# A change to a kernel

A Trainium2 kernel in raw Bass. Each change is traced through the code before it is run; then its result is given, and at the end why.

## The inputs

From the reference program:

~~~python
kernel_name = 'mk_adaln_d1_jaxref_r8_571bf2'
~~~

The reference program's inputs, by name, type and shape:

~~~text
L0_attn_X: float32 [4, 256, 256]
L0_attn_W_in: float32 [768, 256]
L0_attn_b_in: float32 [768]
L0_attn_W_out: float32 [256, 256]
L0_attn_b_out: float32 [256]
L0_ffn_router_w: float32 [8, 256]
L0_ffn_Wg: float32 [8, 704, 256]
L0_ffn_Wu: float32 [8, 704, 256]
L0_ffn_Wd: float32 [8, 256, 704]
L0_c: float32 [4, 256]
L0_wmod: float32 [256, 1536]
~~~

## The kernel

This version passes the check below. Parts that the changes do not touch are left out, as marked.

~~~python
from contextlib import ExitStack
import numpy as np
import concourse.bass as bass
from concourse import mybir
ALU = mybir.AluOpType
ACT = mybir.ActivationFunctionType
AX = mybir.AxisListType
F32 = mybir.dt.float32
U32 = mybir.dt.uint32
I32 = mybir.dt.int32
P = 128
B, S, D = 4, 256, 256
E, F = 8, 704
TOKENS = B * S
TT = TOKENS // P
TB = S // P
DC = D // P
# ... lines 18 to 21 left out
ROW = D + 4
# ... lines 23 to 29 left out
MODS = 6
SHIFT_A, SCALE_A, GATE_A, SHIFT_B, SCALE_B, GATE_B = range(MODS)
# ... lines 32 to 38 left out
C_ID, C_TRI, C_ONE = 0, P, 2 * P
# ... lines 40 to 43 left out
C_COLS = C_TOKEN + 2 * TT
R_C, R_BIN, R_BOUT, R_ROUTER = 0, B * DC, B * DC + 6, B * DC + 8
R_ALL = R_ROUTER + E * DC
T_BOUT = R_BOUT - R_BIN
def shape_constants():
    keep = np.zeros((P, C_COLS), np.float32)
# ... lines 50 to 71 left out
def layer(nc, X, W_in, b_in, W_out, b_out, router_w, Wg, Wu, Wd, cond, wmod,
          keep_d, swap_d, rot_feature_d, rot_token_d, out):
    ctx = ExitStack()
    with ctx:
        def sb(name, cols, dt=F32, parts=P):
            return ctx.enter_context(nc.sbuf_tensor(name, [parts, cols], dt))
# ... lines 78 to 82 left out
        bank = [ctx.enter_context(nc.psum_tensor(f"bank{i}", [P, 512], F32)) for i in range(8)]
# ... lines 84 to 87 left out
        rows1 = sb("rows1", TT * ROW)
        rows2 = sb("rows2", TT * ROW)
        gate_b = sb("gate_b", B * D)
        keep = sb("keep", C_COLS)
# ... lines 92 to 101 left out
        stats = sb("stats", TT * 6)
        mean_var = sb("mean_var", TT * 2)
        var_eps = sb("var_eps", TT)
        rstd = sb("rstd", TT)
        stats2 = sb("stats2", TT * 6)
        mean_var2 = sb("mean_var2", TT * 2)
        var_eps2 = sb("var_eps2", TT)
        rstd2 = sb("rstd2", TT)
        ksq = sb("ksq", TT)
        ksq_max = sb("ksq_max", TT)
# ... lines 112 to 118 stand in the diff
            def take(n):
                at[0] += n
                return buf[:, at[0] - n:at[0]]
# ... lines 122 to 130 stand in the diff
        rot_token = early2(4 * P)
        late1, late2 = under(W1, 6 * W1_EXP), under(W2, 6 * W2_EXP)
        hT = late1(DC * TOKENS)
        mod_b = late1(B * 2 * D)
        wA = late1(2 * DC * D)
        w_outT = late1(DC * D)
        kv = late2(2 * TB * 2 * D)
        rot_feature = late2(2 * S)
        sink = late2(D)
        ksw = late2(D)
# ... lines 141 to 148 stand in the diff
        y_sb = [staged[1][:, D + F + r * D:D + F + (r + 1) * D] for r in range(2)]
        act = staged[2][:, 0:F]
        actT = staged[2][:, F:F + FC * P]
        dest = [sb(f"dest{r}", 1, U32) for r in range(2)]
# ... lines 153 to 161 stand in the diff
        til = sb("til", 24 * E)
        tile_e = sb("tile_e", 24)
        tile_ei = sb("tile_ei", 24, I32)
        slot_i = [sb(f"slot_i{k}", TT, U32) for k in range(2)]
        def v3(ap, a):
            return ap.rearrange("p (a b) -> p a b", a=a)
        def turned(k):
            return keep[:, C_ID:C_ID + P] if k == P else keep[0:k, C_ID:C_ID + k]
# ... lines 170 to 172 left out
        def kv_b(b):
            return kv[:, (b % 2) * TB * 2 * D:(b % 2 + 1) * TB * 2 * D]
        def kv_at(b, t):
            return kv_b(b)[:, t * 2 * D:(t + 1) * 2 * D]
        def kvp_col(b, t, dc):
            return (b * TB + t) * D + dc * P
# ... lines 179 to 187 stand in the diff
        x_in = [sem(f"x_in{b}") for b in range(B)]
        staged_in = [sem(f"staged_in{r}") for r in range(STAGED)]
        xs_in = [sem(f"xs_in{r}") for r in range(4)]
        y_out = [sem(f"y_out{r}") for r in range(2)]
        wmod_in = [sem(f"wmod_in{n}") for n in range(3)]
        part_in = [sem(f"part_in{b}") for b in range(B)]
# ... lines 194 to 201 stand in the diff
        route_last = route_mid + ROUTE_GROUPS
        def by_act(g):
            return g % 2 == 0 or route_first <= g < route_last
        def wait_turned(eng, upto):
            eng.wait_ge(s["turn_act"], sum(by_act(g) for g in range(upto)))
            eng.wait_ge(s["turn_dve"], sum(not by_act(g) for g in range(upto)))
        def wait_out(eng, g):
            n = sum(by_act(h) == by_act(g) for h in range(g + 1))
            eng.wait_ge(s["turn_act" if by_act(g) else "turn_dve"], n)
        def step_groups(k):
            at = FIRST + sum(STEP_GROUPS[:k])
            return range(at, at + STEP_GROUPS[k])
        def matrix_place(e, m):
            return (3 * e + m) % STAGED, (3 * e + m) // STAGED
        def last_group(q):
# ... lines 217 to 227 stand in the diff
        def group_moves(g):
            if g < 3:
                return [(0, 512, P, v3(w_inT, DC)[:, :, 2 * g * P:2 * g * P + 2 * P], DC)]
            if g == 3:
                return [(0, 256, P, v3(w_inT, DC)[:, :, 6 * P:7 * P], DC)]
            if g == 4:
                return [(0, 512, P, w_outT, None)]
            e, k = (g - FIRST) // GROUPS_E, (g - FIRST) % GROUPS_E
# ... lines 236 to 251 left out
        def at_step(k, off):
            b = k - off
            return [b] if 0 <= b < B else []
# ... lines 255 to 263 left out
        def _(sp):
            def load_x(b):
                sp.dma_start(v3(x[:, b * TB * D:(b + 1) * TB * D], TB),
                             X[b].rearrange("(t p) d -> p t d", p=P)).then_inc(x_in[b], 16)
            def load_wmod(n):
                sp.dma_start(v3(wmod_sb, DC)[:, :, 2 * n * D:2 * (n + 1) * D],
                             wmod.rearrange("(c p) n -> p c n", p=P)[:, :, 2 * n * D:2 * (n + 1) * D]
                             ).then_inc(wmod_in[n], 16)
            sp.dma_start(keep[:], keep_d).then_inc(s["const_in"], 16)
            load_wmod(0)
# ... lines 274 to 283 stand in the diff
                load_x(b)
            def load_matrix(q):
                e, m = divmod(q, 3)
                r = q % STAGED
                if q >= STAGED:
                    sp.wait_ge(s["turn_done"], last_group(q - STAGED) + 1)
                if m < 2:
                    W = (Wg, Wu)[m]
                    full = (FC - 1) * P
                    sp.dma_start(v3(staged[r][:, 0:(FC - 1) * D], FC - 1),
                                 W[e, 0:full].rearrange("(c p) d -> p c d", p=P)).then_inc(staged_in[r], 16)
                    sp.dma_start(staged[r][0:F_LAST, (FC - 1) * D:FC * D], W[e, full:F]).then_inc(staged_in[r], 16)
                else:
# ... lines 297 to 303 stand in the diff
            sp.wait_ge(s["modrow_out"], 16)
            for b in range(B):
                sp.dma_start(mod_b[:, b * 2 * D:(b + 1) * 2 * D],
                             modrow_d[b:b + 1, 0:2 * D].to_broadcast([P, 2 * D])).then_inc(s["modb_in"], 16)
                sp.dma_start(gate_b[:, b * D:(b + 1) * D],
                             modrow_d[b:b + 1, 2 * D:3 * D].to_broadcast([P, D])).then_inc(s["gateb_in"], 16)
            sp.wait_ge(s["empty_ok"], 2)
            sp.dma_start(slots_d.rearrange("(j p) n -> p j n", p=P),
                         empty[:].rearrange("p (a n) -> p a n", a=1).to_broadcast([P, SLOT_TILES, ROW])).then_inc(s["empty_out"], 16)
            for q in range(STAGED, 3 * E):
                load_matrix(q)
            sp.wait_ge(s["slots_out"], 16 * 2 * TT)
            sp.wait_ge(s["turn_done"], ALL_GROUPS)
            def load_slots(i, r):
                if not (isinstance(i, int) and i == 0):
                    sp.wait_ge(s["y_ok"], 4 * i + r - 3)
                sp.dma_start(xs[r], slots_d[bass.ds((4 * i + r) * P, P), :]).then_inc(xs_in[r], 16)
# ... lines 321 to 327 left out
            for r in range(2):
                sp.wait_ge(y_out[r], 16 * len(range(r, SLOT_TILES, 2)))
# ... lines 330 to 334 left out
            for b in range(B):
                sp.wait_ge(s["fin_ok"], b + 1)
# ... lines 337 to 340 left out
        def _(pe):
            def turn(g):
# ... lines 343 to 345 left out
                if g < 3:
                    for j in range(2):
                        for dc in range(DC):
                            ec = 2 * g + j
                            mm = pe.transpose(bk[:, (dc * 2 + j) * P:(dc * 2 + j + 1) * P],
                                              w_in_nat[:, ec * D + dc * P:ec * D + (dc + 1) * P], turned(P))
                elif g == 3:
                    for dc in range(DC):
                        mm = pe.matmul(bk[:, dc * P:(dc + 1) * P], w_in_nat[:, dc * P:(dc + 1) * P],
                                       swap[:], start=True, stop=True)
                elif g == 4:
                    for ec in range(DC):
                        for dc in range(DC):
                            mm = pe.transpose(bk[:, dc * D + ec * P:dc * D + (ec + 1) * P],
                                              w_out_nat[:, ec * D + dc * P:ec * D + (dc + 1) * P], turned(P))
                else:
                    e, k = (g - FIRST) // GROUPS_E, (g - FIRST) % GROUPS_E
                    if k < 6:
# ... lines 364 to 367 left out
                        for fc in (2 * n, 2 * n + 1):
                            rows = min(P, F - fc * P)
                            for kc in range(DC):
                                c = kc * PIECES[n] + (fc % 2) * P
                                mm = pe.transpose(bk[:, c:c + rows],
                                                  staged[r][0:rows, fc * D + kc * P:fc * D + (kc + 1) * P],
                                                  turned(rows))
                    else:
# ... lines 376 to 379 left out
                        for fc in (2 * n, 2 * n + 1):
                            rows = min(P, F - fc * P)
                            for hc in range(DC):
                                c = (fc % 2) * D + hc * P
                                mm = pe.transpose(bk[0:rows, c:c + P],
                                                  staged[r][:, hc * F + fc * P:hc * F + fc * P + rows], turned(P))
                mm.then_inc(s["turn_done"], 1)
            def mod_rows(n):
                pe.wait_ge(wmod_in[n], 16)
                for kc in range(DC):
                    mm = pe.matmul(bank[3 + n][0:B, :], condT[:, kc * B:(kc + 1) * B],
# ... lines 391 to 398 stand in the diff
            pe.wait_ge(s["const_in"], 16)
            pe.wait_ge(s["condsrc"], 16)
            pe.transpose(bank[2][:, 0:R_BIN], small_rows[0:R_BIN, :], turned(R_BIN)).then_inc(s["cond_done"], 1)
            pe.wait_ge(s["cond_ok"], 1)
            mod_rows(0)
            pe.wait_ge(s["smallsrc"], 16 * 4)
# ... lines 405 to 411 stand in the diff
                    pe.wait_ge(s["xn_ok"], b + 1)
                    if b:
                        pe.wait_ge(s["hT_ok"], DC * b)
                    else:
                        pe.wait_ge(s["smallT_ok"], 1)
# ... lines 417 to 423 stand in the diff
                    pe.wait_ge(s["small_in"], 16)
                    turn(3)
                    pe.wait_ge(s["modA_ok"], 1)
                    pe.matmul(bank[6][:, 3 * DC * B:3 * DC * B + 1], swap[:], smallT[:, 0:1],
                              start=True, stop=True).then_inc(s["bq_done"], 1)
                    mod_rows(1)
# ... lines 430 to 436 stand in the diff
                    pe.wait_ge(s["q1_ok"], min(k - 1, B))
                    if b:
                        pe.wait_ge(s["asum_ok"], b)
                    for dc in range(DC):
                        for t in range(TB):
                            mm = pe.matmul(bank[6][:, S + dc:S + dc + 1], kvp[:, kvp_col(b, t, dc):kvp_col(b, t, dc) + P],
                                           kinv[:, b * TB + t:b * TB + t + 1],
                                           start=(t == 0), stop=(t == TB - 1))
                    mm.then_inc(s["a_done"], 1)
                for b in at_step(k, 1):
# ... lines 447 to 453 stand in the diff
                            pe.wait_ge(s["kvsb_ok"], TB * (b - 1) + t + 1)
                        for dc in range(DC):
                            col = dc * TOKENS + b * S + t * P
                            mm = pe.matmul(bank[3 + t][:, :], hT[:, col:col + P],
                                           v3(w_inT, DC)[:, dc, D:3 * D], start=(dc == 0), stop=(dc == DC - 1))
                        mm.then_inc(s["kv_done"], 1)
# ... lines 460 to 464 left out
                    for bk, c, w0 in ((5, 0, 0), (5, S, 6 * P), (6, 0, P)):
                        for dc in range(DC):
                            mm = pe.matmul(bank[bk][:, c:c + S], v3(w_inT, DC)[:, dc, w0:w0 + P],
                                           hT[:, dc * TOKENS + b * S:dc * TOKENS + (b + 1) * S],
                                           start=(dc == 0), stop=(dc == DC - 1))
                    mm.then_inc(s["q_done"], 1)
                for b in at_step(k, 4):
# ... lines 472 to 475 left out
                    for ec in range(DC):
                        for dc in range(DC):
                            c = (b % 2) * DC * D + dc * D + ec * P
                            mm = pe.matmul(bank[7][:, ec * S:(ec + 1) * S], wA[:, c:c + P],
                                           qT[:, dc * TOKENS + b * S:dc * TOKENS + (b + 1) * S],
                                           start=(dc == 0), stop=(dc == DC - 1))
                    mm.then_inc(s["y_done"], 1)
                for b in at_step(k, 5):
# ... lines 484 to 488 left out
                    for t in range(TB):
                        for dc in range(DC):
                            mm = pe.transpose(bank[5][:, t * D + dc * P:t * D + (dc + 1) * P],
                                              hT[:, dc * TOKENS + b * S + t * P:dc * TOKENS + b * S + (t + 1) * P],
                                              turned(P))
                    mm.then_inc(s["tz_done"], 1)
                for b in at_step(k, 6):
                    pe.wait_ge(s["h2_ok"], b + 1)
                    if b:
                        pe.wait_ge(s["h2T_ok"], b)
                    for t in range(TB):
                        for dc in range(DC):
                            c = (b * TB + t) * ROW + dc * P
                            mm = pe.transpose(bank[2][:, dc * S + t * P:dc * S + (t + 1) * P],
                                              rows1[:, c:c + P], turned(P))
                    mm.then_inc(s["th_done"], 1)
                for b in at_step(k, 7):
                    pe.wait_ge(s["h2T_ok"], b + 1)
                    for t in range(TB):
                        for dc in range(DC):
                            mm = pe.matmul(bank[3][:, (b * TB + t) * E:(b * TB + t + 1) * E],
                                           h2T[:, dc * S + t * P:dc * S + (t + 1) * P],
                                           smallT_r[:, :, dc], start=(dc == 0), stop=(dc == DC - 1))
                    mm.then_inc(s["r_done"], 1)
                for g in step_groups(k):
# ... lines 514 to 528 stand in the diff
            def turn_slots(i, c):
                pe.wait_ge(xs_in[c % 4], 16 * (i + c // 4) + 16)
                for dc in range(DC):
                    mm = pe.transpose(bank[0][:, dc * P:(dc + 1) * P], xs[c % 4][:, dc * P:(dc + 1) * P], turned(P))
                mm.then_inc(s["xt_done"], 1)
            def gate_up(i, c):
                e = pe.value_load(tile_ei[0:1, bass.ds(4 * i + c, 1)], min_val=0, max_val=E - 1)
                pe.wait_ge(s["slotT_ok"], 4 * i + c + 1)
                for n, w in enumerate(PIECES):
                    for kc in range(DC):
                        mm = pe.matmul(bank[2 + n][:, 0:2 * w], slotT[:, kc * P:(kc + 1) * P],
                                       W1[:, bass.ds(e * W1_EXP + (kc * W1_COLS + 2 * PIECE * n), 2 * w)],
                                       start=(kc == 0), stop=(kc == DC - 1))
                    mm.then_inc(s["gu_done"], 1)
                return e
            def turn_act(i, c):
                pe.wait_ge(s["act_ok"], len(PIECES) * (4 * i + c + 1))
                for fc in range(FC):
                    rows = min(P, F - fc * P)
                    bk, col = (bank[5], fc * P) if fc < 4 else (bank[6], (fc - 4) * P)
                    mm = pe.transpose(bk[0:rows, col:col + P], act[:, fc * P:fc * P + rows], turned(P))
                    if fc == 3:
                        mm.then_inc(s["at_done"], 1)
                mm.then_inc(s["at_done"], 1)
            def down(i, c):
# ... lines 554 to 558 left out
                for fc in range(FC):
                    rows = min(P, F - fc * P)
                    mm = pe.matmul(bank[7][:, 0:D], actT[0:rows, fc * P:(fc + 1) * P],
# ... lines 562 to 566 left out
            pe.wait_ge(s["tile_ok"], 1)
# ... lines 568 to 577 left out
        def _(sc):
            sc.dma_start(small_rows[:], cond.rearrange("b (c p) -> (b c) p", p=P)).then_inc(s["condsrc"], 16)
            r0 = R_BOUT - R_BIN
            r1 = R_ROUTER - R_BIN
            sc.dma_start(rest_rows[0:r0, :], b_in.rearrange("(c p) -> c p", p=P)).then_inc(s["smallsrc"], 16)
            sc.dma_start(rest_rows[r0:r1, :], b_out.rearrange("(c p) -> c p", p=P)).then_inc(s["smallsrc"], 16)
            sc.dma_start(rest_rows[r1:, :], router_w.rearrange("e (c p) -> (e c) p", p=P)).then_inc(s["smallsrc"], 32)
            sc.dma_start(swap[:], swap_d).then_inc(s["small_in"], 16)
            sc.wait_ge(s["cond_done"], 1)
# ... lines 587 to 590 left out
            def turn_out(g):
                sc.wait_ge(s["turn_done"], g + 1)
                evacuate(copy, g).then_inc(s["turn_act"], 1)
            turn_out(0)
            for k in range(STEPS):
                for b in at_step(k, 0):
                    sc.wait_ge(s["t_done"], b + 1)
                    if b == 0:
                        sc.wait_ge(s["modA_ok"], 1)
                    for dc in range(DC):
                        sc.activation(hT[:, dc * TOKENS + b * S:dc * TOKENS + (b + 1) * S],
                                      bank[2][:, dc * S:(dc + 1) * S], ACT.Identity,
# ... lines 603 to 608 stand in the diff
                        sc.wait_ge(s["mod_ok"], 1)
                    for t in range(TB):
                        sc.wait_ge(s["kvsb_ok"], b * TB + t + 1)
                        if b or t:
                            sc.wait_ge(s["ksq_ok"], b * TB + t)
                        sc.activation(sink, kv_at(b, t)[:, 0:D], ACT.Square,
                                      accum_out=ksq[:, b * TB + t:b * TB + t + 1]).then_inc(s["ksq_ok"], 1)
                    sc.wait_ge(s["q_done"], b + 1)
                    sc.activation(qT[:, TOKENS + b * S:TOKENS + (b + 1) * S], bank[6][:, 0:S], ACT.Identity,
                                  bias=smallT[:, 1:2]).then_inc(s["q1_ok"], 1)
                    for dc in range(DC):
                        h = hT[:, dc * TOKENS + b * S:dc * TOKENS + (b + 1) * S]
                        sc.activation(h, h, ACT.Identity, scale=modcol(GATE_A, dc, b),
                                      bias=gate_bias[:, dc * B + b:dc * B + b + 1]).then_inc(s["hg_ok"], 1)
                for b in at_step(k, 6):
# ... lines 624 to 629 stand in the diff
                        sc.wait_ge(s["sub_ok"], 1)
                        sc.activation(rt[1][:], rt[0][:], ACT.Exp).then_inc(s["expo_ok"], 1)
                    if by_act(g):
                        wait_places(sc, g)
                        turn_out(g)
            for g in range(route_mid, ALL_GROUPS):
                if by_act(g):
                    wait_places(sc, g)
                    turn_out(g)
            def slots_out(i, c):
                sc.wait_ge(s["xt_done"], 4 * i + c + 1)
                sc.activation(slotT, bank[0][:, 0:D], ACT.Copy).then_inc(s["slotT_ok"], 1)
            def tile_step(i, c):
                for n, w in enumerate(PIECES):
                    sc.wait_ge(s["gu_done"], len(PIECES) * (4 * i + c) + n + 1)
                    sc.activation(sig[:, n * PIECE:n * PIECE + w], bank[2 + n][:, 0:w], ACT.Silu).then_inc(s["sig_ok"], 1)
                if not (isinstance(i, int) and c == SLOT_TILES - 1):
                    slots_out(i, c + 1)
                sc.wait_ge(s["at_done"], 2 * (4 * i + c) + 2)
                sc.activation(actT[:, 4 * P:5 * P], bank[6][:, 0:P], ACT.Copy)
                sc.activation(actT[0:F_LAST, 5 * P:6 * P], bank[6][0:F_LAST, P:2 * P], ACT.Copy).then_inc(s["actT_a"], 1)
            sc.wait_ge(s["turn_done"], ALL_GROUPS)
            slots_out(0, 0)
            turns(sc, tile_step)
        def bc_mid(ap, n):
            return ap.rearrange("p (a m) -> p a m", a=1).to_broadcast([P, n, ap.shape[1]])
# ... lines 656 to 661 stand in the diff
            ve.tensor_tensor(v3(rt[0][:], TT), v3(lg[:], TT), bc_last(r8[0][:], E), ALU.subtract).then_inc(s["sub_ok"], 1)
            rev = bc_mid(keep[:, C_REV:C_REV + E], TT)
            cur, mx = lg, r8[0]
            for n, sel in ((0, rt[3]), (1, rt[4])):
                if n:
                    link(ve.scalar_tensor_tensor(rt[2][:], rt[3][:], -3.0e38, lg[:], ALU.mult, ALU.add))
                    link(ve.tensor_reduce(r8[1][:], v3(rt[2][:], TT), AX.X, ALU.max))
                    cur, mx = rt[2], r8[1]
                link(ve.tensor_tensor(v3(sel[:], TT), v3(cur[:], TT), bc_last(mx[:], E), ALU.is_equal))
# ... lines 671 to 677 stand in the diff
                link(ve.tensor_tensor(rt[6][:], rt[1][:], sel[:], ALU.mult))
                link(ve.tensor_reduce(r8[3 + n][:], v3(rt[6][:], TT), AX.X, ALU.add))
            link(ve.tensor_tensor(r8[5][:], r8[3][:], r8[4][:], ALU.add))
            link(ve.reciprocal(r8[5][:], r8[5][:]))
            rows = [v3(r[:], TT) for r in (rows1, rows2)]
            ve.wait_ge(s["y_done"], B)
            for n in range(2):
                ve.tensor_tensor(rows[n][:, :, WEIGHT], r8[3 + n][:], r8[5][:], ALU.mult)
                ve.tensor_copy(rows[n][:, :, DEST], keep[:, C_TOKEN + n * TT:C_TOKEN + (n + 1) * TT])
                ve.memset(rows[n][:, :, WEIGHT + 1:ROW], 0.0)
            ve.wait_ge(s["cnt_done"], 1)
# ... lines 689 to 697 left out
            for n, sel in ((0, rt[3]), (1, rt[4])):
                link(ve.tensor_tensor(rt[6][:], rt[7][:], sel[:], ALU.mult))
                link(ve.tensor_reduce(r8[6][:], v3(rt[6][:], TT), AX.X, ALU.add))
                ve.tensor_copy(slot_i[n][:], r8[6][:]).then_inc(s["slots_ok"], 1)
                ve.wait_ge(s["slots_ok"], n + 1)
            link(ve.tensor_tensor(v3(til[:], 24), bc_mid(incl, 24), bc_last(keep[:, C_TILE:C_TILE + 24], E), ALU.is_le))
            link(ve.tensor_reduce(tile_e[:], v3(til[:], 24), AX.X, ALU.add))
            ve.tensor_scalar(tile_ei[:], tile_e[:], float(E - 1), None, ALU.min).then_inc(s["tile_ok"], 1)
        @block.vector
        def _(ve):
            links = [0]
            def link(ins):
                links[0] += 1
                ins.then_inc(s["dchain"], 1)
                ve.wait_ge(s["dchain"], links[0])
            def turn_out(g):
                ve.wait_ge(s["turn_done"], g + 1)
                evacuate(ve.tensor_copy, g).then_inc(s["turn_dve"], 1)
            def norm_stats(b, src, st, mv, ve_, inc_st, inc_ve):
                for t in range(TB):
                    j = b * TB + t
                    ve.bn_stats(st[:, j * 6:(j + 1) * 6], src[:, j * D:(j + 1) * D]).then_inc(s[inc_st], 1)
                for t in range(TB):
                    j = b * TB + t
                    ve.wait_ge(s[inc_st], 2 * b * TB + t + 1)
                    ve.bn_aggr(mv[:, 2 * j:2 * j + 2], st[:, j * 6:(j + 1) * 6]).then_inc(s[inc_st], 1)
                ve.wait_ge(s[inc_st], 2 * (b + 1) * TB)
                ve.tensor_scalar(ve_[:, b * TB:(b + 1) * TB],
                                 mv[:, 2 * b * TB:2 * (b + 1) * TB].rearrange("p (t c) -> p t c", c=2)[:, :, 1],
# ... lines 727 to 749 stand in the diff
                link(ve.tensor_scalar(t1, g, -1.0, None, ALU.mult))
                link(ve.tensor_tensor(t1, t1, g, ALU.max))
                ve.tensor_scalar(t2, g, 0.0, 2.0, ALU.is_ge, ALU.mult)
# ... lines 753 to 770 stand in the diff
            link(guard(ga, gatetmp[:, 0:n8], gatetmp[:, n8:2 * n8]))
            for dc in range(DC):
# ... lines 773 to 789 stand in the diff
                    ve.wait_ge(s["asum_ok"], b + 1)
                    if b >= 2:
                        ve.wait_ge(s["y_done"], b - 1)
                    for dc in range(DC):
                        c = (b % 2) * DC * D + dc * D
                        ve.tensor_scalar(wA[:, c:c + D], w_outT[:, dc * D:(dc + 1) * D],
                                         attn_sum[:, b * DC + dc:b * DC + dc + 1], None, ALU.mult).then_inc(s["wA_ok"], 1)
                for b in at_step(k, 1):
# ... lines 798 to 800 left out
                    for t in range(TB):
                        ve.wait_ge(s["kv_done"], b * TB + t + 1)
                        if b >= 2:
                            ve.wait_ge(s["kvp_ok"], b - 1)
                        ve.tensor_tensor(kv_at(b, t), bank[3 + t][:], bias_kv, ALU.add).then_inc(s["kvsb_ok"], 1)
                    ve.wait_ge(s["q_done"], b + 1)
                    if b:
                        ve.wait_ge(s["qr_ok"], b)
                    ve.scalar_tensor_tensor(qsin, bank[5][:, S:2 * S], bias_q[:, 0:1], rot_feature[:, S:2 * S],
# ... lines 810 to 815 stand in the diff
                    for dc in range(DC):
                        h = hT[:, dc * TOKENS + b * S:dc * TOKENS + (b + 1) * S]
                        ve.scalar_tensor_tensor(h, bank[7][:, dc * S:(dc + 1) * S], modcol(GATE_A, dc, b), h,
                                                ALU.mult, ALU.add).then_inc(s["z_ok"], 1)
                for b in at_step(k, 5):
                    ve.wait_ge(s["tz_done"], b + 1)
                    xb = x[:, b * TB * D:(b + 1) * TB * D]
# ... lines 823 to 842 stand in the diff
                if not by_act(g):
                    wait_places(ve, g)
                    turn_out(g)
            def mult_pieces(i, c):
                for n, w in enumerate(PIECES):
                    ve.wait_ge(s["sig_ok"], len(PIECES) * (4 * i + c) + n + 1)
                    ve.tensor_tensor(act[:, n * PIECE:n * PIECE + w], bank[2 + n][:, w:2 * w],
                                     sig[:, n * PIECE:n * PIECE + w], ALU.mult).then_inc(s["act_ok"], 1)
            def result(i, c, r):
# ... lines 852 to 855 left out
                ve.tensor_scalar(y_sb[r], bank[7][:, 0:D], xs[c % 4][:, WEIGHT:WEIGHT + 1], None,
                                 ALU.mult).then_inc(s["y_ok"], 1)
# ... lines 858 to 866 left out
            for b in range(B):
# ... lines 868 to 872 left out
                ve.tensor_tensor(x[:, cols], part1[:, cols], x[:, cols], ALU.add).then_inc(s["fin_ok"], 1)
        @block.gpsimd
        def _(po):
            po.memset(empty[:], 0.0).then_inc(s["empty_ok"], 1)
            po.wait_ge(s["empty_ok"], 1)
            po.memset(empty[:, DEST:DEST + 1], float(NOWHERE)).then_inc(s["empty_ok"], 1)
            po.wait_ge(s["half_ok"], 1)
            kc_ = [0]
            def klink(ins):
# ... lines 882 to 889 stand in the diff
                for b in at_step(k, 1):
                    if b == 0:
                        po.wait_ge(s["rott_in"], 16)
                    po.wait_ge(s["q0_ok"], 2 * (b + 1))
                    q = qT[:, b * S:(b + 1) * S]
                    po.tensor_tensor(q, q, qsin, ALU.add).then_inc(s["qr_ok"], 1)
                    po.wait_ge(s["kvsb_ok"], TB * (b + 1))
                    kvb = v3(kv_b(b), TB)
# ... lines 898 to 901 left out
                    po.wait_ge(s["ksq_ok"], TB * (b + 1))
                    if b:
                        po.wait_ge(s["kvp_ok"], b)
                    for t in range(TB):
                        kt = kv_at(b, t)[:, 0:P].rearrange("p (i two) -> p i two", two=2)[:, :, ::-1]
                        ins = po.tensor_tensor(ksw[:, t * P:(t + 1) * P].rearrange("p (i two) -> p i two", two=2), kt,
                                               rot_token[:, (2 + t) * P:(3 + t) * P].rearrange("p (i two) -> p i two", two=2),
                                               ALU.mult)
                    klink(ins)
                    klink(po.tensor_tensor(k1, k1, v3(rot_token[:, 0:2 * P], TB), ALU.mult))
                    klink(po.tensor_tensor(k1, k1, kr, ALU.add))
                    po.tensor_tensor(v3(kvp[:, b * TB * D:(b + 1) * TB * D], TB), kvb[:, :, 0:D], kvb[:, :, D:2 * D],
                                     ALU.mult).then_inc(s["kvp_ok"], 1)
                    cols = slice(b * TB, (b + 1) * TB)
# ... lines 916 to 938 stand in the diff
                for t in range(TT):
                    po.indirect_dma_start(slots_d, bass.IndirectOffsetOnAxis(slot_i[n][:, t:t + 1], 0),
                                          rows[:, t * ROW:(t + 1) * ROW], None,
                                          bounds_check=SLOTS - 1, oob_is_err=False).then_inc(s["slots_out"], 16)
            last_part = po.to_reg(2 * TOKENS - 1)
            for j in range(SLOT_TILES):
                r = j % 2
                po.wait_ge(s["y_ok"], j + 1)
# ... lines 947 to 962 left out
~~~

## The check

Each version is built for the chip and then run in the instruction-level simulator with its race detector on. The run must end, and the outputs must be finite and agree with the reference within bounds. A version can fail by a data race, a semaphore race, a deadlock, NaN or inf, wrong values, a read of memory that it has not written, or a refusal by the build. The simulator fills memory that was never written with NaN and refuses most reads of bytes that still belong to an earlier tile.

## Change 1, to the kernel above

~~~diff
--- before.py
+++ after.py
@@ -112,7 +112,8 @@
         kinv = sb("kinv", TT)
         attn_sum = sb("attn_sum", B * DC)
         modrow = sb("modrow", MODS * D, parts=B)
-        modtmp = sb("modtmp", 2 * D, parts=B)
+        scratch = sb("scratch", 2 * D)
+        modtmp = scratch[0:B, :]
         empty = sb("empty", ROW)
         def under(buf, start):
             at = [start]
@@ -122,9 +123,8 @@
             return take
         early1, early2 = under(W1, 4 * W1_EXP), under(W2, 4 * W2_EXP)
         wmod_sb = early1(DC * MODS * D)
-        w_space = wmod_sb
         w_inT = early1(DC * 7 * P)
-        xn = early1(TB * D)
+        xn = [early1(TB * D), wmod_sb[:, 2 * MODS * D - TB * D:]]
         w_in_nat = early2(6 * D)
         w_out_nat = early2(DC * D)
         bias_kv = early2(2 * D)
@@ -141,8 +141,8 @@
         qT = rows2[:, 0:DC * TOKENS]
         kvp = rows1[:, 0:TT * D]
         qsin = sb("qsin", S)[:]
-        xn2 = [w_space[:, k * TB * D:(k + 1) * TB * D] for k in range(2)]
-        h2T = w_space[:, 2 * TB * D:2 * TB * D + DC * S]
+        h2T = kv[:, 0:DC * S]
+        diff = [kv[:, DC * S + t * D:DC * S + (t + 1) * D] for t in range(TB)]
         xs = [staged[0][:, r * ROW:(r + 1) * ROW] for r in range(4)]
         slotT = staged[1][:, 0:D]
         sig = staged[1][:, D:D + F]
@@ -153,9 +153,11 @@
         part1 = W1[:, 0:TT * D]
         part2 = W1[:, TT * D:2 * TT * D]
         NR = TT * E
+        SUM0 = 8 * E
         lg = sb("lg", NR)
         rt = [sb(f"rt{i}", NR) for i in range(8)]
-        chosen = sb("chosen", E + NR)
+        chosen = sb("chosen", NR)
+        tiles_sum = [scratch[:, i * P:(i + 1) * P] for i in range(3)]
         r8 = [sb(f"r8_{i}", TT) for i in range(8)]
         cnt = sb("cnt", 8 * E)
         stp = sb("stp", E * 8)
@@ -179,9 +181,9 @@
         smallT_r = smallT[:, R_ROUTER - R_BIN:R_ALL - R_BIN].rearrange("p (e c) -> p e c", c=DC)
         names = """const_in small_in rotf_in rott_in win_in wout_in bkv_in modrow_out modb_in gateb_in
             empty_ok empty_out half_ok smallsrc small_done smallT_ok cond_ok condsrc cond_done modT_done modrow_done bq_done modA_ok mod_ok dchain
-            modrow_ok turn_done turn_act turn_dve stat_ok veps_ok rstd_ok xn_ok t_done hT_ok kv_done q_done kvsb_ok
+            rowsA_ok row_ga_ok rowsB_ok turn_done turn_act turn_dve stat_ok veps_ok rstd_ok xn_ok t_done hT_ok kv_done q_done kvsb_ok
             ksq_ok kchain kvp_ok kinv_ok q0_ok qr_ok q1_ok hg_ok a_done asum_ok wA_ok y_done z_ok tz_done x2_ok stat2_ok veps2_ok
-            rstd2_ok xn2_ok h2chain h2_ok th_done h2T_ok r_done expo_ok sub_ok sel_ok cnt_done tile_ok slots_ok ids1_ok ids2_ok
+            rstd2_ok diff_ok h2_ok th_done h2T_ok r_done expo_ok sub_ok sel_ok sums_ok cnt_done tile_ok slots_ok ids2_ok
             slots_out gu_done sig_ok act_ok xt_done slotT_ok at_done actT_a actT_v down_done y_ok
             fin_ok finchain out_done""".split()
         s = {n: sem(n) for n in names}
@@ -194,8 +196,8 @@
         FIRST = 5
         GROUPS_E = 9
         STEPS = 11
-        STEP_GROUPS = [0, 1, 2, 2, 2, 4, 5, 5, 4, 2, 6]
-        ROUTE_GROUPS = 12
+        STEP_GROUPS = [0, 1, 2, 2, 2, 4, 6, 6, 6, 5, 3]
+        ROUTE_GROUPS = 10
         ALL_GROUPS = FIRST + GROUPS_E * E
         route_first = FIRST + sum(STEP_GROUPS[:-1])
         route_mid = FIRST + sum(STEP_GROUPS)
@@ -217,11 +219,17 @@
             e, m = divmod(q, 3)
             return FIRST + GROUPS_E * e + (4 + m if m < 2 else 8)
         def wait_places(eng, g):
-            late = [h for h in range(FIRST + GROUPS_E * 4, ALL_GROUPS) if by_act(h) == by_act(g)]
-            if g == late[0]:
-                eng.wait_ge(s["r_done"], B)
-                eng.wait_ge(s["kvp_ok"], B)
-                eng.wait_ge(s["h2_ok"], B)
+            for e in (4, 6):
+                late = [h for h in range(FIRST + GROUPS_E * e, ALL_GROUPS) if by_act(h) == by_act(g)]
+                if g != late[0]:
+                    continue
+                if e == 4:
+                    eng.wait_ge(s["q_done"], B)
+                    eng.wait_ge(s["kvsb_ok"], B * TB)
+                    eng.wait_ge(s["kvp_ok"], B)
+                    eng.wait_ge(s["modrow_done"], 3)
+                else:
+                    eng.wait_ge(s["r_done"], B)
         def w1_col(kc, m, f):
             n, w = f // PIECE, PIECES[f // PIECE]
             return kc * W1_COLS + 2 * PIECE * n + m * w + f % PIECE
@@ -274,10 +282,10 @@
             load_x(0)
             sp.dma_start(v3(w_in_nat, 6), W_in.rearrange("(c p) d -> p c d", p=P)).then_inc(s["win_in"], 16)
             load_wmod(1)
+            load_x(1)
             load_wmod(2)
             sp.dma_start(bias_kv, b_in[D:3 * D].rearrange("(a n) -> a n", a=1).to_broadcast([P, 2 * D])).then_inc(s["bkv_in"], 16)
             sp.dma_start(rot_feature, rot_feature_d).then_inc(s["rotf_in"], 16)
-            load_x(1)
             sp.dma_start(rot_token, rot_token_d).then_inc(s["rott_in"], 16)
             sp.dma_start(v3(w_out_nat, DC), W_out.rearrange("(c p) d -> p c d", p=P)).then_inc(s["wout_in"], 16)
             for b in range(2, B):
@@ -297,7 +305,7 @@
                     sp.dma_start(v3(staged[r][:, 0:DC * F], DC),
                                  Wd[e].rearrange("(c p) f -> p c f", p=P)).then_inc(staged_in[r], 32)
             load_matrix(0)
-            sp.wait_ge(s["modrow_ok"], MODS)
+            sp.wait_ge(s["rowsB_ok"], 4)
             sp.dma_start(modrow_d, modrow[:, SHIFT_B * D:MODS * D]).then_inc(s["modrow_out"], 16)
             for q in range(1, STAGED):
                 load_matrix(q)
@@ -391,8 +399,8 @@
                                    v3(wmod_sb, DC)[:, kc, 2 * n * D:2 * (n + 1) * D],
                                    start=(kc == 0), stop=(kc == DC - 1))
                 mm.then_inc(s["modrow_done"], 1)
-            def turn_mod(m0, m1, rows):
-                pe.wait_ge(s["modrow_ok"], rows)
+            def turn_mod(m0, m1, rows_ok, rows):
+                pe.wait_ge(rows_ok, rows)
                 for c in range(m0 * DC, m1 * DC):
                     mm = pe.transpose(bank[6][:, c * B:(c + 1) * B], modrow[:, c * P:(c + 1) * P], turned(B))
                 mm.then_inc(s["modT_done"], 1)
@@ -405,7 +413,7 @@
             pe.transpose(bank[2][:, R_BIN:R_ALL], rest_rows[:, :], turned(R_ALL - R_BIN)).then_inc(s["small_done"], 1)
             pe.wait_ge(s["win_in"], 16)
             turn(0)
-            turn_mod(SHIFT_A, GATE_A, 2)
+            turn_mod(SHIFT_A, GATE_A, s["rowsA_ok"], 2)
             turn(1)
             for k in range(STEPS):
                 for b in at_step(k, 0):
@@ -417,7 +425,7 @@
                     for t in range(TB):
                         for dc in range(DC):
                             mm = pe.transpose(bank[2][:, dc * S + t * P:dc * S + (t + 1) * P],
-                                              xn[:, t * D + dc * P:t * D + (dc + 1) * P], turned(P))
+                                              xn[b % 2][:, t * D + dc * P:t * D + (dc + 1) * P], turned(P))
                     mm.then_inc(s["t_done"], 1)
                 if k == 0:
                     turn(2)
@@ -430,7 +438,7 @@
                     mod_rows(2)
                     pe.wait_ge(s["wout_in"], 16)
                     turn(4)
-                    turn_mod(GATE_A, SHIFT_B, 3)
+                    turn_mod(GATE_A, SHIFT_B, s["row_ga_ok"], 1)
                 for b in at_step(k, 3):
                     pe.wait_ge(s["kvp_ok"], b + 1)
                     pe.wait_ge(s["kinv_ok"], b + 1)
@@ -447,7 +455,7 @@
                     pe.wait_ge(s["hT_ok"], DC * (b + 1))
                     if b == 0:
                         wait_turned(pe, FIRST)
-                        pe.wait_ge(s["modrow_ok"], MODS)
+                        pe.wait_ge(s["rowsB_ok"], 3)
                         pe.wait_ge(s["mod_ok"], 1)
                     for t in range(TB):
                         if b:
@@ -514,15 +522,12 @@
                     turn(g)
                 if k == STEPS - 1:
                     pe.wait_ge(s["sel_ok"], 1)
-                    pe.matmul(bank[4][:, 0:NR], keep[:, C_TRI:C_TRI + P], chosen[:, E:E + NR], start=True, stop=False)
-                    for d in range(2, TT):
-                        pe.matmul(bank[4][:, d * E:NR], keep[:, C_ONE:C_ONE + P], chosen[:, E:E + (TT - d) * E],
-                                  start=False, stop=False, skip_group_check=True)
-                    pe.matmul(bank[4][:, 0:NR], keep[:, C_ONE:C_ONE + P], chosen[:, 0:NR], start=False,
-                              stop=True)
-                    for t in range(TT):
-                        mm = pe.matmul(bank[7][:, 0:E], keep[:, C_ONE:C_ONE + P], chosen[:, E + t * E:E + (t + 1) * E],
-                                       start=(t == 0), stop=(t == TT - 1))
+                    pe.matmul(bank[4][:, 0:NR], keep[:, C_TRI:C_TRI + P], chosen[:], start=True, stop=False)
+                    pe.wait_ge(s["sums_ok"], 1)
+                    pe.matmul(bank[4][:, 0:NR], keep[:, C_ONE:C_ONE + P],
+                              tiles_sum[2][:, SUM0 - E:SUM0 - E + NR], start=False, stop=True)
+                    mm = pe.matmul(bank[7][:, 0:E], keep[:, C_ONE:C_ONE + P],
+                                   tiles_sum[2][:, SUM0 + NR - E:SUM0 + NR], start=True, stop=True)
                     mm.then_inc(s["cnt_done"], 1)
                     for g in range(route_mid, ALL_GROUPS):
                         turn(g)
@@ -603,6 +608,11 @@
                                       scale=modcol(SCALE_A, dc, b), bias=modcol(SHIFT_A, dc, b)).then_inc(s["hT_ok"], 1)
                 if k == 0:
                     turn_out(2)
+                    for m in (SHIFT_B, SCALE_B, GATE_B):
+                        sc.wait_ge(s["modrow_done"], m // 2 + 1)
+                        sc.wait_ge(s["row_ga_ok"], 1)
+                        sc.activation(modrow[:, m * D:(m + 1) * D], bank[3 + m // 2][0:B, m % 2 * D:(m % 2 + 1) * D],
+                                      ACT.Identity, bias=1.0 if m == SCALE_B else 0.0).then_inc(s["rowsB_ok"], 1)
                     turn_out(4)
                 for b in at_step(k, 1):
                     if b == 0:
@@ -624,6 +634,8 @@
                     sc.wait_ge(s["th_done"], b + 1)
                     if b:
                         sc.wait_ge(s["r_done"], b)
+                    else:
+                        sc.wait_ge(s["kvp_ok"], B - 1)
                     sc.activation(h2T, bank[2][:], ACT.Copy).then_inc(s["h2T_ok"], 1)
                 for g in step_groups(k):
                     if k == STEPS - 1 and g == step_groups(k)[2]:
@@ -656,6 +668,8 @@
         def bc_last(ap, n):
             return ap.rearrange("p (m a) -> p m a", a=1).to_broadcast([P, ap.shape[1], n])
         def routing_choice(ve, link):
+            for i in range(3):
+                ve.memset(tiles_sum[i][:, 0:SUM0], 0.0)
             ve.wait_ge(s["r_done"], B)
             link(ve.tensor_copy(lg[:], bank[3][:, 0:NR]))
             link(ve.tensor_reduce(r8[0][:], v3(lg[:], TT), AX.X, ALU.max))
@@ -671,7 +685,18 @@
                 link(ve.tensor_tensor(v3(sel[:], TT), v3(sel[:], TT), rev, ALU.mult))
                 link(ve.tensor_reduce(r8[2][:], v3(sel[:], TT), AX.X, ALU.max))
                 link(ve.tensor_tensor(v3(sel[:], TT), v3(sel[:], TT), bc_last(r8[2][:], E), ALU.is_equal))
-            ve.tensor_tensor(chosen[:, E:E + NR], rt[3][:], rt[4][:], ALU.add).then_inc(s["sel_ok"], 1)
+            ve.tensor_tensor(chosen[:], rt[3][:], rt[4][:], ALU.add).then_inc(s["sel_ok"], 1)
+            ve.wait_ge(s["sel_ok"], 1)
+            for i, d in enumerate((1, 2, 4)):
+                if i == 0:
+                    link(ve.tensor_copy(tiles_sum[2][:, SUM0:SUM0 + NR], chosen[:]))
+                prev, this = tiles_sum[(i + 2) % 3], tiles_sum[i]
+                ins = ve.tensor_tensor(this[:, SUM0:SUM0 + NR], prev[:, SUM0:SUM0 + NR],
+                                       prev[:, SUM0 - d * E:SUM0 - d * E + NR], ALU.add)
+                if i < 2:
+                    link(ins)
+                else:
+                    ins.then_inc(s["sums_ok"], 1)
         def routing_places(ve, link):
             ve.wait_ge(s["expo_ok"], 1)
             for n, sel in ((0, rt[3]), (1, rt[4])):
@@ -727,23 +752,24 @@
                                  EPS, None, ALU.add).then_inc(s[inc_ve], 1)
             def normed(b):
                 ve.wait_ge(s["rstd_ok"], b + 1)
-                if b:
-                    ve.wait_ge(s["t_done"], b)
+                if b == 1:
+                    ve.wait_ge(s["modrow_done"], 3)
+                if b >= 2:
+                    ve.wait_ge(s["t_done"], b - 1)
                 for t in range(TB):
                     j = b * TB + t
-                    ins = ve.tensor_scalar(xn[:, t * D:(t + 1) * D], x[:, j * D:(j + 1) * D],
+                    ins = ve.tensor_scalar(xn[b % 2][:, t * D:(t + 1) * D], x[:, j * D:(j + 1) * D],
                                            mean_var[:, 2 * j:2 * j + 1], rstd[:, j:j + 1],
                                            ALU.subtract, ALU.mult)
                 ins.then_inc(s["xn_ok"], 1)
             ve.memset(half_neg[:], -0.5).then_inc(s["half_ok"], 1)
-            ve.memset(chosen[:, 0:E], 0.0)
             ve.wait_ge(x_in[0], 16)
             norm_stats(0, x, stats, mean_var, var_eps, "stat_ok", "veps_ok")
             normed(0)
             def mod_row(m, out_row):
                 ve.wait_ge(s["modrow_done"], m // 2 + 1)
                 src = bank[3 + m // 2][0:B, m % 2 * D:(m % 2 + 1) * D]
-                if m in (SCALE_A, SCALE_B):
+                if m == SCALE_A:
                     return ve.tensor_scalar(out_row, src, 1.0, None, ALU.add)
                 return ve.tensor_copy(out_row, src)
             def guard(g, t1, t2):
@@ -753,18 +779,20 @@
                 link(ve.tensor_scalar(t1, t1, GATE_MIN, None, ALU.max))
                 return ve.scalar_tensor_tensor(g, t2, -1.0, t1, ALU.add, ALU.mult)
             for m in (SHIFT_A, SCALE_A):
-                mod_row(m, modrow[:, m * D:(m + 1) * D]).then_inc(s["modrow_ok"], 1)
+                mod_row(m, modrow[:, m * D:(m + 1) * D]).then_inc(s["rowsA_ok"], 1)
             ve.wait_ge(s["small_done"], 1)
             ve.tensor_copy(smallT[:], bank[2][:, R_BIN:R_ALL]).then_inc(s["smallT_ok"], 1)
             n16, n8 = GATE_A * DC * B, DC * B
             ve.wait_ge(s["modT_done"], 1)
             ve.tensor_copy(mod[:, 0:n16], bank[6][:, 0:n16]).then_inc(s["modA_ok"], 1)
             turn_out(1)
+            ve.wait_ge(x_in[1], 16)
+            norm_stats(1, x, stats, mean_var, var_eps, "stat_ok", "veps_ok")
             turn_out(3)
             ve.wait_ge(s["bq_done"], 1)
             link(ve.tensor_copy(bias_q[:], bank[6][:, 3 * DC * B:3 * DC * B + 1]))
-            for m in (GATE_A, SHIFT_B, SCALE_B):
-                mod_row(m, modrow[:, m * D:(m + 1) * D]).then_inc(s["modrow_ok"], 1)
+            mod_row(GATE_A, modrow[:, GATE_A * D:(GATE_A + 1) * D]).then_inc(s["row_ga_ok"], 1)
+            normed(1)
             ve.wait_ge(s["modT_done"], 2)
             ga = mod[:, n16:n16 + n8]
             link(ve.tensor_copy(ga, bank[6][:, n16:n16 + n8]))
@@ -773,17 +801,10 @@
                 ins = ve.tensor_scalar(gate_bias[:, dc * B:(dc + 1) * B], ga[:, dc * B:(dc + 1) * B],
                                        smallT[:, T_BOUT + dc:T_BOUT + dc + 1], None, ALU.mult)
             ins.then_inc(s["mod_ok"], 1)
-            gb = modrow[:, GATE_B * D:MODS * D]
-            link(mod_row(GATE_B, gb))
-            guard(gb, modtmp[:, 0:D], modtmp[:, D:2 * D]).then_inc(s["modrow_ok"], 1)
             for k in range(STEPS):
-                for b in at_step(k, 0):
-                    if b:
+                for b in at_step(k, -1):
+                    if b > 1:
                         normed(b)
-                for b in at_step(k, -1):
-                    if b:
-                        ve.wait_ge(x_in[b], 16)
-                        norm_stats(b, x, stats, mean_var, var_eps, "stat_ok", "veps_ok")
                 for b in at_step(k, 3):
                     ve.wait_ge(s["a_done"], b + 1)
                     ve.tensor_copy(attn_sum[:, b * DC:(b + 1) * DC], bank[6][:, S:S + DC]).then_inc(s["asum_ok"], 1)
@@ -810,6 +831,12 @@
                                             ALU.add, ALU.mult).then_inc(s["q0_ok"], 1)
                     ve.scalar_tensor_tensor(qT[:, b * S:(b + 1) * S], bank[5][:, 0:S], smallT[:, 0:1],
                                             rot_feature[:, 0:S], ALU.add, ALU.mult).then_inc(s["q0_ok"], 1)
+                for b in at_step(k, -2):
+                    ve.wait_ge(x_in[b], 16)
+                    norm_stats(b, x, stats, mean_var, var_eps, "stat_ok", "veps_ok")
+                if k == 1:
+                    ve.wait_ge(s["rowsB_ok"], 3)
+                    guard(modrow[:, GATE_B * D:MODS * D], modtmp[:, 0:D], modtmp[:, D:2 * D]).then_inc(s["rowsB_ok"], 1)
                 for b in at_step(k, 4):
                     ve.wait_ge(s["y_done"], b + 1)
                     ve.wait_ge(s["hg_ok"], DC * (b + 1))
@@ -823,20 +850,28 @@
                     ve.tensor_tensor(xb, bank[5][:], xb, ALU.add).then_inc(s["x2_ok"], 1)
                     ve.wait_ge(s["x2_ok"], b + 1)
                     norm_stats(b, x, stats2, mean_var2, var_eps2, "stat2_ok", "veps2_ok")
+                    if b == 0:
+                        ve.wait_ge(s["modb_in"], 16 * B)
+                        ve.wait_ge(s["kvp_ok"], B - 1)
+                    else:
+                        ve.wait_ge(s["h2_ok"], b)
+                    for t in range(TB):
+                        j = b * TB + t
+                        ve.scalar_tensor_tensor(diff[t], x[:, j * D:(j + 1) * D], mean_var2[:, 2 * j:2 * j + 1],
+                                                mod_b[:, b * 2 * D + D:(b + 1) * 2 * D],
+                                                ALU.subtract, ALU.mult).then_inc(s["diff_ok"], 1)
                 for g in step_groups(k):
                     if not by_act(g):
                         wait_places(ve, g)
                         turn_out(g)
                 for b in at_step(k, 5):
                     ve.wait_ge(s["rstd2_ok"], b + 1)
-                    if b >= 2:
-                        ve.wait_ge(s["h2_ok"], b - 1)
                     for t in range(TB):
                         j = b * TB + t
-                        ins = ve.tensor_scalar(xn2[b % 2][:, t * D:(t + 1) * D], x[:, j * D:(j + 1) * D],
-                                               mean_var2[:, 2 * j:2 * j + 1], rstd2[:, j:j + 1],
-                                               ALU.subtract, ALU.mult)
-                    ins.then_inc(s["xn2_ok"], 1)
+                        ve.wait_ge(s["diff_ok"], j + 1)
+                        ins = ve.scalar_tensor_tensor(rows1[:, j * ROW:j * ROW + D], diff[t], rstd2[:, j:j + 1],
+                                                      mod_b[:, b * 2 * D:b * 2 * D + D], ALU.mult, ALU.add)
+                    ins.then_inc(s["h2_ok"], 1)
             routing_choice(ve, link)
             routing_places(ve, link)
             for g in range(route_last, ALL_GROUPS):
@@ -882,8 +917,8 @@
                 kc_[0] += 1
                 ins.then_inc(s["kchain"], 1)
                 po.wait_ge(s["kchain"], kc_[0])
-            for k in range(-1, STEPS):
-                for b in at_step(k, -1):
+            for k in range(-2, STEPS):
+                for b in at_step(k, -2):
                     po.wait_ge(s["veps_ok"], b + 1)
                     po.tensor_tensor(rstd[:, b * TB:(b + 1) * TB], var_eps[:, b * TB:(b + 1) * TB],
                                      half_neg[:, 0:TB], ALU.pow).then_inc(s["rstd_ok"], 1)
@@ -916,23 +951,19 @@
                     klink(po.tensor_scalar(ksq_max[:, cols], ksq[:, cols], TINY, None, ALU.max))
                     po.tensor_tensor(kinv[:, cols], ksq_max[:, cols], half_neg[:, 0:TB], ALU.pow).then_inc(s["kinv_ok"], 1)
                 for b in at_step(k, 5):
-                    if b == 0:
-                        po.wait_ge(s["modb_in"], 16 * B)
                     po.wait_ge(s["veps2_ok"], b + 1)
                     po.tensor_tensor(rstd2[:, b * TB:(b + 1) * TB], var_eps2[:, b * TB:(b + 1) * TB],
                                      half_neg[:, 0:TB], ALU.pow).then_inc(s["rstd2_ok"], 1)
-                    po.wait_ge(s["xn2_ok"], b + 1)
-                    xn_b = v3(xn2[b % 2], TB)
-                    sc_b = bc_mid(mod_b[:, b * 2 * D + D:(b + 1) * 2 * D], TB)
-                    sh_b = bc_mid(mod_b[:, b * 2 * D:b * 2 * D + D], TB)
-                    klink(po.tensor_tensor(xn_b, xn_b, sc_b, ALU.mult))
-                    rb = rows1[:, b * TB * ROW:(b + 1) * TB * ROW].rearrange("p (t r) -> p t r", t=TB)[:, :, 0:D]
-                    po.tensor_tensor(rb, xn_b, sh_b, ALU.add).then_inc(s["h2_ok"], 1)
-            po.wait_ge(s["y_done"], B)
+                for b in at_step(k, 8):
+                    po.wait_ge(s["y_done"], B)
+                    po.wait_ge(s["h2_ok"], b + 1)
+                    r1, r2 = (v3(r[:], TT)[:, b * TB:(b + 1) * TB, 0:D] for r in (rows1, rows2))
+                    po.tensor_scalar(r2, r1, 1.0, 0.0, ALU.mult, ALU.add).then_inc(s["ids2_ok"], 1)
+            b = B - 1
             po.wait_ge(s["h2_ok"], B)
-            r1, r2 = (v3(r[:], TT)[:, :, 0:D] for r in (rows1, rows2))
+            r1, r2 = (v3(r[:], TT)[:, b * TB:(b + 1) * TB, 0:D] for r in (rows1, rows2))
             po.tensor_scalar(r2, r1, 1.0, 0.0, ALU.mult, ALU.add).then_inc(s["ids2_ok"], 1)
-            po.wait_ge(s["ids2_ok"], 1)
+            po.wait_ge(s["ids2_ok"], B)
             po.wait_ge(s["empty_out"], 16)
             for n, rows in enumerate((rows1, rows2)):
                 po.wait_ge(s["slots_ok"], n + 1)
~~~

### Trace

1. The hunks in order.
 - `scratch` [128,512] replaces `modtmp`, which becomes its rows 0:B. `w_space` goes, and `xn` becomes two buffers, the second being the last 512 columns of `wmod_sb`.
 - `xn2` goes. `h2T` and `diff` move into `kv[:, 0:1024]`. `chosen` shrinks to NR=64, and `tiles_sum` is three 128-column slices of `scratch`.
 - Semaphores: `modrow_ok` splits into `rowsA_ok`, `row_ga_ok` and `rowsB_ok`; `diff_ok` and `sums_ok` are new.
 - `STEP_GROUPS`, `ROUTE_GROUPS` and `wait_places` change. `load_x(1)` moves ahead of `load_wmod(2)`.
 - PE waits and the counting matmuls change. ACT makes three modulation rows. DVE takes over the second norm's scale and shift, and norms are scheduled earlier. Pool copies `rows2` per batch.

2. `xn[1]`. `wmod_sb` has 2·6·256=3072 columns, so `xn[1]` is 2560:3072: chunk kc=1, columns 1024:1536, the n=2 part. Could `normed(1)` overwrite weights still to be read? It has `ve.wait_ge(s["modrow_done"], 3)`, which follows `mod_rows(2)`, and that follows the DMA. `normed(2)` reuses `xn[0]` after t_done 1; `normed(3)` reuses `xn[1]` after t_done 2. Both are the right transposes.

3. Start order, looking for a cycle.
 - DVE runs turn_out(1), x_in[1], norm_stats(1), turn_out(3), bq_done, the GATE_A row (modrow_done 2), then `normed(1)` (rstd_ok 2, modrow_done 3).
 - Pool at k=-2 and -1 serves b=0 and 1 from veps_ok 1 and 2.
 - PE's `mod_rows(2)` shows only wmod_in[2]. Its later `turn_mod` wants row_ga_ok 1, set before `normed(1)`.
 - ACT, after turn_out(2), wants modrow_done 2 and 3 and row_ga_ok; none of these needs turn_out(4).
 No cycle appears. The bank waits inside `turn` are left out.

4. Later norms. DVE does stats b=2 at k=0 and b=3 at k=1, and normed(2) at k=1, normed(3) at k=2. Pool does rstd b=2 at k=0 and b=3 at k=1. At k=1 Pool first waits for veps_ok 4, which DVE sets after its b=0 q work. Does that q work need Pool's k=1? `qr_ok` and `kvp_ok` are waited only under `if b` and `if b >= 2`, so with b=0 neither applies, and Pool proceeds.

5. Modulation banks. SHIFT_B is bank 4 columns 256:512; SCALE_B and GATE_B are bank 5. DVE's GATE_A read is bank 4 as well, a collision if simultaneous: the Trainium skill's PSUM page counts two engines on one bank and quadrant, reads included. ACT's `sc.wait_ge(s["row_ga_ok"], 1)` orders them. PE rewrites banks 3 to 6 at step 1 after rowsB_ok 3 and mod_ok. The bank 6 transposes follow row_ga_ok, which follows the linked bias_q read. ACT gives SCALE_B its +1 by bias, and both immediates are ordinary affine operands for Identity.

6. `rowsB_ok`: ACT makes 1 to 3. DVE waits for 3 at k=1, runs `guard`, makes 4, and SP waits for 4. The fourth increment cannot stand in for one of the first three, since DVE waited for them. SP loaded matrix 0 before that wait, enough for group 5 in step 1; the guard precedes DVE's step groups, so later matrices are not locked out.

7. `h2T`=kv 0:512, `diff`=512:768 and 768:1024, all in the half used by b=0 and 2. After kvp_ok 3, are there readers left? Pool waited `ksq_ok` 6 before that, so ACT's squares are done, and the kvp product is Pool's final read of that half. b=3 lives in 1024:2048. ACT has `sc.wait_ge(s["kvp_ok"], B - 1)`, DVE likewise. Each later `h2T` waits r_done b, each later `diff` h2_ok b.

8. The DVE second norm: `(x-mean)*scale`, then `*rstd + shift`. This equals the old sequence. The mean is settled because `norm_stats` waits for its aggregates; diff_ok j+1 (1..8) and rstd2_ok cover the same-engine reads, needed since the Vector page says the drain does not protect a scalar read. mod_b waits modb_in 64. Pool's rstd2 needs only veps2_ok, set before the diff.

9. rows1 overlays kvp. h2 of b=0 writes columns 0:516, touching kvp of b=0 and the first four columns of b=1 (512:1024). DVE at k=4 waited a_done 2. For b=1, 520:1036 reaches into b=2; a_done 3 is waited at k=5, h2 comes at k=6. For b=2, 1040:1556 reaches into b=3, and a_done 4 is waited at k=6. The overwrite is always behind the read.

10. Pool's copies to rows2 (overlaying qT) at k=8, 9, 10 and a tail: each has y_done 4 or follows it, plus h2_ok b+1. Step 8 puts rstd2 of b=3 ahead of the wait, so DVE is not starved. ids2_ok totals 4 and the scatter waits B. DVE's WEIGHT and DEST columns are disjoint from 0:D, and have y_done B.

11. Groups. The new sum is 37, so route_first=39, route_mid=42, route_last=52; groups 39 to 51 go to ACT. Index [2] at k=10 is 41, present. Expert 4 begins at 41: ACT waits there, DVE at 53. Expert 6 begins at 59: DVE waits there, ACT at 60. Early regions: w_inT and xn end with q_done 4 on in-order PE, bias_kv with kvsb_ok 8, rot_token with kvp_ok 4, wmod with modrow_done 3. Late regions (hT, wA, mod_b, kv) are behind r_done 4, which follows h2_ok 4 through th_done and h2T. ACT at 41 waits sub_ok; DVE reaches it from r_done without needing group 41.

12. Prefix sums. Each slice is 64 zeros and 64 data. Shifts 1, 2, 4 go 2→0→1→2. The rewrite of slice 2 follows linked reads; lowest read column is 64-32=32, zeroed. Window 56:120 of the result is the exclusive sum, 120:128 the total; with the triangular matmul this equals the removed sum. PE waits sums_ok before both uses. `scratch` was guard's: modb_in 64 was waited by DVE at k=5 and descends from rowsB_ok 4, so guard is finished before the memset. The memsets precede a chain of waited DVE instructions on a strict FIFO.

13. No fault is found. The riskiest access is `diff`/`h2T` inside `kv`, closed by the `kvp_ok` B-1 waits, with the rows1/kvp overlap closed by a_done. Left-out waits in `turn` and the bank 5 and 7 stages remain unseen. The forecast is a pass.

Verdict before the run: it passes the check (chance of passing: 84 in 100).

### Result

The version passed the check.

## Why change 1 passed

A near version failed with a data race:

~~~text
PsumBankConflict: PSUM bank conflict (core 0): Activation READ(bank4) and the earlier DVE READ(bank4) both use PSUM bank 4, partitions 0-31, and nothing orders them: the earlier instruction is DVE instruction #21 and engine Activation is only synchronized with DVE instructions through #13.
Prior Instruction I-2116 : DVE TensorCopy wait:S[modrow_done]>=2 out=[dt.float32@modrow_set+512:[[1536, 4], [1, 256]]] in=[dt.float32@bank4_set:[[512, 4], [1, 256]]]  update:S[row_ga_ok]++1
[cut]
~~~

From that version to this one:

~~~diff
--- before.py
+++ after.py
@@ -611,4 +611,5 @@
                     for m in (SHIFT_B, SCALE_B, GATE_B):
                         sc.wait_ge(s["modrow_done"], m // 2 + 1)
+                        sc.wait_ge(s["row_ga_ok"], 1)
                         sc.activation(modrow[:, m * D:(m + 1) * D], bank[3 + m // 2][0:B, m % 2 * D:(m % 2 + 1) * D],
                                       ACT.Identity, bias=1.0 if m == SCALE_B else 0.0).then_inc(s["rowsB_ok"], 1)
~~~

The place that the near version breaks is PSUM bank 4. `mod_rows(1)` fills it: GATE_A is columns 0:256, SHIFT_B is columns 256:512. Before the change DVE read both, in one queue. Now DVE copies GATE_A while ACT evacuates SHIFT_B, and both start from `modrow_done` at 2, which orders each behind PE but not against the other.

The near version lacked only `sc.wait_ge(s["row_ga_ok"], 1)`. Its message names that pair: DVE I-2116 reads bank 4 columns 0:256, writes `modrow` from column 512 and increments `row_ga_ok`; the Activation read of bank 4 was synchronized with DVE only through #13, short of #21. Disjoint columns do not help, nor does it matter that both are reads. The added line makes ACT wait for the copy's completion increment. SCALE_B and GATE_B lie in bank 5, which this DVE copy does not touch.

The deciding rule is on the Trainium skill's PSUM page: two engines must not access one bank × 32-partition quadrant at once, reads against reads included. The message applies the same rule to partitions 0-31.

The wait adds no cycle among the printed lines: the GATE_A copy comes before `normed(1)` on DVE and waits for none of ACT's three rows.

On a chip. No chip run of this version is shown, and a pass in the simulator leaves that open.

The trace in hindsight. The forecast was right. Step 5 decided it: it named bank 4, the two readers and the wait that the near version lacks. One clause of step 8 is wrong: Pool writes `rstd2`, so `rstd2_ok` covers a cross-engine read; the same-engine read there is that of `diff`, a tensor, which `diff_ok` covers.

Recounted and agreeing: `xn[1]` at 2560:3072, groups 39, 42 and 52, `ACT` at 41 and 60 and DVE at 53 and 59 in `wait_places`, the window 56:120.

Step 3 rests partly on left-out waits in `turn`, as it said; step 10 takes the value of WEIGHT and DEST from left-out lines, and step 13 leaves the bank 5 and 7 waits unseen. The pass settles these doubts for the simulator. Step 13 ranked `kv` as riskiest; the near run shows a fault at bank 4, while removing the `kvp_ok` waits is not run.

To carry over. When a change moves some evacuations of a PSUM bank to a second engine, check that a semaphore orders the two engines' accesses to that bank × quadrant, even when both only read and their columns are disjoint; a shared wait on the producing matmul does not.
